# A change to a kernel

A Trainium2 kernel in raw Bass. Each change is traced through the code before it is run; then its result is given, and at the end why.

## The inputs

From the reference program:

~~~python
kernel_name = 'mk_macaron_d2_jaxref_r8_14e3b7'
~~~

The reference program's inputs, by name, type and shape:

~~~text
L0_attn_hidden_states: float32 [4, 512, 128]
L0_attn_attention_mask: float32 [4, 128]
L0_attn_rel_embeddings: float32 [64, 128]
L0_attn_Wq: float32 [128, 128]
L0_attn_bq: float32 [128]
L0_attn_Wk: float32 [128, 128]
L0_attn_bk: float32 [128]
L0_attn_Wv: float32 [128, 128]
L0_attn_bv: float32 [128]
L0_attn_Wo: float32 [128, 128]
L0_attn_bo: float32 [128]
L0_attn_ln_scale: float32 [128]
L0_attn_ln_bias: float32 [128]
L0_ffn_switch_w: float32 [128, 8]
L0_ffn_switch_b: float32 [8]
L0_ffn_w1: float32 [8, 128, 512]
L0_ffn_b1: float32 [8, 512]
L0_ffn_w2: float32 [8, 512, 128]
L0_ffn_b2: float32 [8, 128]
L1_attn_Wk: float32 [128, 128]
L1_attn_bk: float32 [128]
L1_attn_Wq: float32 [128, 128]
L1_attn_bq: float32 [128]
L1_attn_Wv: float32 [128, 128]
L1_attn_bv: float32 [128]
L1_attn_Wp: float32 [128, 128]
L1_attn_bp: float32 [128]
L1_ffn_signatures_raw: float32 [64, 128]
L1_ffn_knot_values: float32 [8]
L1_ffn_temperature: float32 [1]
L1_ffn_compress_w1: float32 [128, 32]
L1_ffn_compress_b1: float32 [32]
L1_ffn_compress_w2: float32 [32, 2]
L1_ffn_compress_b2: float32 [2]
L1_ffn_spline_w1: float32 [64, 2, 16]
L1_ffn_spline_b1: float32 [64, 16]
L1_ffn_spline_w2: float32 [64, 16, 1]
L1_ffn_spline_b2: float32 [64, 1]
L1_ffn_directions: float32 [64, 128]
L1_ffn_norm_gamma: float32 [128]
L1_ffn_norm_beta: float32 [128]
L1_ffn_output_scale: float32 [1]
~~~

## The kernel

This version passes the check below. Parts that the changes do not touch are left out, as marked.

~~~python
from contextlib import ExitStack, contextmanager
import numpy as np
import concourse.bass as bass
from concourse import mybir
F32 = mybir.dt.float32
BF16 = mybir.dt.bfloat16
I32 = mybir.dt.int32
ALU = mybir.AluOpType
ACT = mybir.ActivationFunctionType
AX = mybir.AxisListType
P = 128
B, S, D = 4, 512, 128
TILES = B * S // P
# ... lines 14 to 149 left out
def keep_busy(pe, bank, ident, x, count):
    for _ in range(count):
        pe.matmul(bank, ident[:, :], x[:, 0:4, :].rearrange("p t d -> p (t d)"), start=True, stop=True)
# ... lines 153 to 161 left out
def constants_phase(nc, ctx, x, x_dram, xs_dram):
    def sb(n, shape, dt=F32):
        return ctx.enter_context(nc.sbuf_tensor(f"c_{n}", shape, dt))
    c = {
        "ident": sb("ident", [P, P]),
# ... lines 167 to 185 left out
    with nc.Block() as block:
# ... lines 187 to 194 left out
        def _(dve):
            dve.memset(c["ident"][:, :], 1.0).then_inc(filled, 1)
# ... lines 197 to 203 left out
        def _(pool):
# ... lines 205 to 207 left out
            pool.affine_select(c["ident"][:, :], c["ident"][:, :], compare_op=ALU.is_equal, fill=0.0,
# ... lines 209 to 232 left out
def ffn_phase(nc, kept, name, x, arrivals, consts, w, scratch_dram, aside=None, late=None, closing=None):
    c = consts
    xs_dram, ys_dram = scratch_dram
    with ExitStack() as ctx:
        own_sems = []
        def sb(n, shape, dt=F32):
            return ctx.enter_context(nc.sbuf_tensor(f"{name}_{n}", shape, dt))
        def ps(n, shape, dt=F32):
            return ctx.enter_context(nc.psum_tensor(f"{name}_{n}", shape, dt))
# ... lines 242 to 244 left out
        def soft_dma_sem(n):
            return kept.enter_context(nc.semaphore(f"{name}_{n}"))
# ... lines 247 to 281 left out
        before = sb("before", [P, EXPERTS, EXPERTS])
# ... lines 283 to 299 left out
        psY = ps("psY", [P, 512])
        if closing:
            closing.prepare(sb, ps, sem, psT, late.ps)
        ys_banks = [psR[:, 0:P], psY[:, 0:P]]
        def ps_logits(g):
            return (psR, psY)[g % 2][:, 0:4 * EXPERTS].rearrange("p (t e) -> p t e", t=4)
# ... lines 306 to 315 left out
        scattered = soft_dma_sem("scattered")
# ... lines 317 to 338 left out
        with nc.Block() as block:
            @block.sync
            def _(sp):
# ... lines 342 to 380 left out
                sp.wait_ge(scattered, 16 * TILES)
# ... lines 382 to 394 left out
            def _(pool):
                pool.tensor_copy(xn[:, :, D:D + 1], c["token_ids"][:, :].unsqueeze(2)).then_inc(ids_set, 1)
                pool.wait_ge(ids_set, 1)
                for t in range(TILES):
                    if t % 4 == 0:
                        pool.wait_ge(pos_ready, t // 4 + 1)
                    pool.indirect_dma_start(
                        xs_dram[:, :], bass.IndirectOffsetOnAxis(ap=pos_i[:, t:t + 1], axis=0),
                        xn[:, t, 0:XS_COLS], None).then_inc(scattered, 16)
# ... lines 404 to 664 left out
            def _(pe):
                def turn_set(g):
                    for k in range(4):
                        t = 4 * g + k
                        pe.wait_ge(xn_ready, t + 1)
                        last = pe.transpose(psT[:, g % 2, k, :], xn[:, t, 0:D], c["ident"][:, :])
# ... lines 671 to 675 left out
                    last.then_inc(logits_ready, 1)
                def count(g):
                    pe.wait_ge(onehot_ready, g + 1)
                    if g >= 2:
                        pe.wait_ge(pos_ready, g - 1)
                    tiles = slice(4 * g, 4 * g + 4)
                    pe.matmul(ps_rank(g)[:, 0:4, :], c["earlier_b"][:, :], onehot_b[:, tiles, :], start=True, stop=False,
                              skip_group_check=True)
                    for k in range(4):
                        last = pe.matmul(ps_rank(g)[:, k + 1:5, :], c["ones_b"][:, :],
                                         onehot_b[:, 4 * g + k:4 * g + k + 1, :].broadcast_to((P, 4 - k, EXPERTS)),
                                         start=False, stop=(k == 3), skip_group_check=True)
                    last.then_inc(rank_ready, 1)
                if closing:
                    closing.turn(pe, 0)
                    closing.turn(pe, 1)
                    closing.project(pe, 0)
                    closing.turn(pe, 2)
                    closing.project(pe, 1)
                    closing.turn(pe, 3)
                    closing.project(pe, 2)
                    closing.project(pe, 3)
                    for g in range(2):
                        pe.wait_ge(closing.headsT_ready, g + 3)
                        turn_set(g)
                        if g == 0:
                            pe.wait_ge(switch_in, 32)
                        score(g)
                    count(0)
                    turn_set(2)
                    score(2)
                    count(1)
                    turn_set(3)
                    score(3)
                    count(2)
                    count(3)
                else:
                    turn_set(0)
                    pe.wait_ge(switch_in, 32)
                    score(0)
                    turn_set(1)
                    score(1)
                    turn_set(2)
                    count(0)
                    score(2)
                    turn_set(3)
                    count(1)
                    score(3)
                    count(2)
                    count(3)
                pe.wait_ge(weights_in, FFN_LOADS * 16)
                pe.wait_ge(pos_ready, 3)
                pe.transpose(psU[:, 0, 0, 0:EXPERTS * FC], b1[:, :], c["ident"][0:EXPERTS * FC, 0:EXPERTS * FC]).then_inc(b1_psum, 1)
                if aside:
                    aside.multiply(pe)
                pe.wait_ge(b1_ready, 1)
                def turn(s):
                    j = s % UNROLL
                    pe.wait_ge(xs_in[j], 16 * (turn_of(s) + 1))
                    if s >= 2:
                        pe.wait_ge(xsT_ready, s - 1)
                    pe.transpose(psT[:, s % 2, 0, :], xs[:, j, 0:D], c["ident"][:, :]).then_inc(xsT_psum, 1)
                def up(s):
                    j = s % UNROLL
                    pe.wait_ge(xsT_ready, s + 1)
                    pe.wait_ge(mine_in[j], 16 * (turn_of(s) + 1))
                    if s >= 2:
                        pe.wait_ge(h_ready, s - 1)
                    for k in range(FC):
                        last = pe.matmul(psU[:, s % 2, k, :], mine[:, j, k * P:(k + 1) * P], xsT[:, j, :],
                                         start=True, stop=True)
                    last.then_inc(up_ready, 1)
                def down(s):
                    j, row = s % UNROLL, rows.pop(s)
                    pe.wait_ge(h_ready, s + 1)
                    if s >= 2:
                        pe.wait_ge(ys_ready, s - 1)
                    for k in range(FC):
                        last = pe.matmul(ys_banks[s % 2], h[:, j, k, :], part_of(row, SLAB_W2 + k * D, D),
                                         start=(k == 0), stop=(k == FC - 1))
# ... lines 756 to 761 stand in the diff
                        if s - DOWN_LAG + OWNERS_AHEAD < SLOTS:
                            rows[s - DOWN_LAG + OWNERS_AHEAD] = packed_of(pe, s - DOWN_LAG + OWNERS_AHEAD)
                    if UP_LAG <= s < SLOTS + UP_LAG:
                        up(s - UP_LAG)
                    if s < SLOTS:
                        turn(s)
                if late:
                    late.multiply(pe)
        clear_semaphores(nc, own_sems + (closing.own_sems() if closing else []))
class AttentionWeights:
    LOADS = 8
    BLOCK_STORES = 2 * B + 2
    def __init__(self, nc, ctx, name, consts, w, dram):
        self.nc, self.name, self.w, self.dram, self.ident = nc, name, w, dram, consts["ident"]
        self.own_sems = []
        def sb(n, shape):
            return ctx.enter_context(nc.sbuf_tensor(f"{name}_{n}", shape, F32))
        def sem(n):
            self.own_sems.append(ctx.enter_context(nc.semaphore(f"{name}_{n}")))
            return self.own_sems[-1]
        self.wext, self.row_bias = sb("wext", [P, 2, EXT]), sb("row_bias", [P, BATCH_CHUNKS])
        self.wv, self.bv = sb("wv", [P, D]), sb("bv", [P, D])
        self.loaded, self.blocks_out, self.chain = sem("loaded"), sem("blocks_out"), sem("chain")
        self.w_turned, self.w_ready, self.pos_psum, self.pext_ready = (
            sem("w_turned"), sem("w_ready"), sem("pos_psum"), sem("pext_ready"))
        self.wext_psum, self.wext_copied, self.bias_psum, self.wext_ready = (
            sem("wext_psum"), sem("wext_copied"), sem("bias_psum"), sem("wext_ready"))
    @contextmanager
    def scratch(self):
        with ExitStack() as ctx:
            def sb(n, shape):
                return ctx.enter_context(self.nc.sbuf_tensor(f"{self.name}_{n}", shape, F32))
            self.wq, self.wk, self.rel = sb("wq", [P, D]), sb("wk", [P, D]), sb("rel", [2 * BUCKETS, D])
            self.bq, self.bk, self.own_head = sb("bq", [P, 1]), sb("bk", [P, 1]), sb("own_head", [P, HEADS])
            self.turned_w, self.pos = sb("turned_w", [P, 2 * D + 2 * BUCKETS]), sb("pos", [P, 2 * BUCKETS])
            self.pext = sb("pext", [P, 2, EXT])
            self.ps = ctx.enter_context(self.nc.psum_tensor(f"{self.name}_ps", [P, 2, S], F32))
            yield
    def load(self, sp):
        w = self.w
        for dst, src in ((self.wq, w["Wq"]), (self.wk, w["Wk"]), (self.rel, w["rel_embeddings"]), (self.own_head, w["own_head"]),
                         (self.bq, w["bq"].unsqueeze(1)), (self.bk, w["bk"].unsqueeze(1)), (self.wv, w["Wv"]),
                         (self.bv, w["bv"].unsqueeze(0).partition_broadcast(P))):
            sp.dma_start(dst[:, :], src).then_inc(self.loaded, 16)
    def store_blocks(self, sp, n):
        b, side = divmod(n, 2)
        dst = bass.AP(self.dram["stack"][side].tensor, MARGIN + (b * HEADS * 32 + 8) * FAR_PITCH,
                      [(32 * FAR_PITCH, HEADS), (FAR_PITCH, 24), (1, S)])
        src = bass.AP(self.w["block_rows"].tensor, side * 24 * S, [(0, HEADS), (S, 24), (1, S)])
        sp.dma_start(dst, src).then_inc(self.blocks_out, 16)
    def store_edges(self, sp):
        plain = self.w["block_rows"].tensor
        for side in range(2):
            gaps = TABLE_CHUNKS + 1
            sp.dma_start(bass.AP(self.dram["tab"][side].tensor, 0, [(CHUNK_SPAN, gaps), (TAB_SPAN, B), (1, MARGIN)]),
                         bass.AP(plain, 0, [(0, gaps), (0, B), (1, MARGIN)])).then_inc(self.blocks_out, 16)
    def multiply(self, pe):
        ident = self.ident
        pe.wait_ge(self.loaded, 16 * self.LOADS)
        pe.transpose(self.ps[:, 0, 0:D], self.wq[:, :], ident[:, :])
        pe.transpose(self.ps[:, 0, D:2 * D], self.wk[:, :], ident[:, :])
        pe.transpose(self.ps[:, 0, 2 * D:2 * D + 2 * BUCKETS], self.rel[:, :], ident[0:2 * BUCKETS, 0:2 * BUCKETS])\
            .then_inc(self.w_turned, 1)
        pe.wait_ge(self.w_ready, 1)
        pe.matmul(self.ps[:, 1, 0:2 * BUCKETS], self.wk[:, :], self.turned_w[:, 2 * D:], start=True, stop=True)\
            .then_inc(self.pos_psum, 1)
        pe.wait_ge(self.pext_ready, 1)
        for side in range(2):
            lhsT = self.turned_w[:, side * D:side * D + D]
            if side:
                pe.wait_ge(self.wext_copied, 1)
            pe.matmul(self.ps[:, 0, :], lhsT, self.pext[:, side, 0:S], start=True, stop=True).then_inc(self.wext_psum, 1)
            if side:
                pe.wait_ge(self.wext_ready, 1)
            pe.matmul(self.ps[:, 1, 0:EXT - S], lhsT, self.pext[:, side, S:], start=True, stop=True).then_inc(self.wext_psum, 1)
        pe.wait_ge(self.wext_copied, 2)
        for m in range(BATCH_CHUNKS):
            side, k = divmod(m, TABLE_CHUNKS + 1)
            last = pe.matmul(self.ps[:, 0, m:m + 1], self.pext[:, side, k * CHUNK:k * CHUNK + P], (self.bq, self.bk)[side][:, 0:1],
                             start=True, stop=True)
        last.then_inc(self.bias_psum, 1)
    def shape(self, dve):
# ... lines 844 to 857 left out
        dve.tensor_scalar(pext[:, 0, TABLE_ROWS:], self.ident[:, :], inv, None, ALU.mult)
        dve.tensor_copy(pext[:, 1, TABLE_ROWS:], self.ident[:, :]).then_inc(self.pext_ready, 1)
# ... lines 860 to 867 left out
class ClosingWeights:
    def __init__(self, nc, ctx, name, w):
        def sb(n):
            return ctx.enter_context(nc.sbuf_tensor(f"{name}_{n}", [P, D], F32))
# ... lines 872 to 879 left out
def relative_attend(nc, kept, name, x, xn, heads_out, consts, aside, closing, dram):
    c = consts
    ident = c["ident"]
    wext, row_bias, wv, bv = aside.wext, aside.row_bias, aside.wv, aside.bv
    with ExitStack() as ctx:
        own_sems = []
        def sb(n, shape, dt=F32):
            return ctx.enter_context(nc.sbuf_tensor(f"{name}_{n}", shape, dt))
        def ps(n, shape, dt=F32):
            return ctx.enter_context(nc.psum_tensor(f"{name}_{n}", shape, dt))
# ... lines 890 to 912 left out
        ps_t = ps("ps_t", [P, 2, T4, P])
# ... lines 914 to 985 left out
        with nc.Block() as block:
# ... lines 987 to 1128 left out
            def _(act):
# ... lines 1130 to 1132 left out
                def copy_xT(g):
                    act.wait_ge(xT_psum, g + 1)
                    nc.scalar.copy(xnT[:, 4 * g:4 * g + 4, :], ps_t[:, g % 2, :, :]).then_inc(xT_ready, 1)
# ... lines 1136 to 1154 left out
                def copy_turned(u):
                    act.wait_ge(turned_psum, u + 1)
                    nc.scalar.copy(probT[:, u // GROUP % 2, u % GROUP, :, :], ps_t[:, u % 2, :, :]).then_inc(copied_act, 1)
# ... lines 1158 to 1182 left out
            def _(dve):
# ... lines 1184 to 1215 left out
                def copy_turned(u):
                    dve.wait_ge(turned_psum, u + 1)
                    dve.tensor_copy(probT[:, u // GROUP % 2, u % GROUP, :, :], ps_t[:, u % 2, :, :]).then_inc(copied_dve, 1)
# ... lines 1219 to 1248 left out
            def _(pe):
                def turn_tokens(g):
                    for k in range(4):
                        t = 4 * g + k
                        pe.wait_ge(xn_ready, t + 1)
                        if g >= 2 and k == 0:
                            pe.wait_ge(xT_ready, g - 1)
                        last = pe.transpose(ps_t[:, g % 2, k, :], xn[:, t, :], ident[:, :])
                    last.then_inc(xT_psum, 1)
                def row_products(cn, bank):
                    b, m = cn // BATCH_CHUNKS, chunk_of(cn % BATCH_CHUNKS)
                    side, k = chunk_side(m)
                    n = chunk_rows(m)
                    pe.matmul(bank[0:n, :], wext[:, side, k * CHUNK:k * CHUNK + n],
                              xnT[:, T4 * b:T4 * b + T4, :].rearrange("p t q -> p (t q)"), start=True, stop=True).then_inc(tab_psum, 1)
                turn_tokens(0)
                pe.wait_ge(xT_ready, 1)
                pe.wait_ge(aside.wext_ready, 3)
                def early(cn):
                    if cn >= 4:
                        pe.wait_ge(rows_ready, cn - 3)
                    row_products(cn, ps_s[:, cn % 4, :])
                for cn in range(2 * TABLE_CHUNKS):
                    early(cn)
                for g in range(1, 4):
                    turn_tokens(g)
                for cn in range(2 * TABLE_CHUNKS, BATCH_CHUNKS):
                    early(cn)
                pe.wait_ge(xT_ready, 4)
                for cn in range(BATCH_CHUNKS, EARLY):
                    early(cn)
                for b in range(B):
                    if b >= 2:
                        pe.wait_ge(v_ready, b - 1)
                    for t in range(T4):
                        last = pe.matmul((ps_c, ps_g)[b % 2][:, t * P:t * P + P], xnT[:, T4 * b + t, :], wv[:, :], start=True, stop=True)
                    last.then_inc(v_psum, 1)
                pe.wait_ge(rows_ready, EARLY)
                pe.wait_ge(v_ready, B)
                def score(q):
                    n, t = divmod(q, T4)
                    if t == 0:
                        pe.wait_ge(tiles_in[n % 2], 32 * (n // 2) + 32)
                    if q:
                        pe.wait_ge(neg_ready, 4 * q)
                    for j in range(GROUP):
                        r = slice(32 * j, 32 * j + 32)
                        pe.matmul(ps_s[:, j, :], qs[r, n % 2, t * P:t * P + P], ks[r, n % 2, :], start=True, stop=True,
                                  tile_position=(32 * j, 0)).then_inc(scores_psum, 1)
                def turn(u):
                    q, j = divmod(u, GROUP)
                    pe.wait_ge(prob_ready, u + 1)
                    if j < 2:
                        if q:
                            pe.wait_ge(copied_dve, 2 * q - 1 + j)
                    else:
                        pe.wait_ge(copied_act, 2 * q - 1 + j)
                    for i in range(T4):
                        last = pe.transpose(ps_t[:, u % 2, i, :], prob[:, u % SLOTS_, i * P:(i + 1) * P], ident[:, :])
                    last.then_inc(turned_psum, 1)
                def weigh(q):
                    n, t = divmod(q, T4)
                    b, g = divmod(n, GROUPS)
                    pe.wait_ge(copied_act, 2 * q + 2)
                    pe.wait_ge(copied_dve, 2 * q + 2)
                    if q:
                        pe.wait_ge(headT_ready, q)
                    for i in range(T4):
                        for j in range(GROUP):
                            last = pe.matmul(ps_c[32 * j:32 * j + DH + 1, 0:P], v[:, T4 * b + i, GROUP * g + j, :],
                                             probT[:, q % 2, j, i, :], start=(i == 0), stop=(i == T4 - 1), tile_position=(0, 32 * j))
                    last.then_inc(weighed, 1)
                def turn_heads(q):
                    pe.wait_ge(headT_ready, q + 1)
                    if q:
                        pe.wait_ge(heads_ready, q)
                    pe.transpose(ps_g[:, 0:P], headT[:, :], ident[:, :]).then_inc(heads_turned, 1)
                for q in range(QUADS + 3):
                    if q < QUADS:
                        score(q)
                    if 3 <= q:
# ... lines 1330 to 1335 stand in the diff
                    if 2 <= q < QUADS + 2:
                        weigh(q - 2)
                    if 1 <= q <= QUADS:
                        turn(4 * (q - 1) + 2)
                        turn(4 * (q - 1) + 3)
                    if q in late:
                        if late[q] == EARLY + 1:
                            pe.wait_ge(rows_ready, late[q])
                        if 3 <= q:
                            pe.wait_ge(heads_ready, q - 2)
                        row_products(late[q], ps_g[:, :])
        clear_semaphores(nc, own_sems + aside.own_sems)
class AttentionClosing:
    def __init__(self, nc, ctx, name, x, consts, w):
        self.nc, self.name, self.x, self.c = nc, name, x, consts
        self.xn = ctx.enter_context(nc.sbuf_tensor(f"{name}_xn", [P, TILES, D], F32))
        self.heads = ctx.enter_context(nc.sbuf_tensor(f"{name}_heads", [P, T4, B * GROUPS, GROUP * DH], F32))
        self.weights = ClosingWeights(nc, ctx, f"{name}c", w)
    def prepare(self, sb, ps, sem, psT, second_bank):
        self.headsT, self.y = sb("headsT", [P, TILES, P]), sb("y", [P, TILES, D])
        self.scaled, self.gained = sb("scaled", [P, TILES, D]), sb("gained", [P, TILES, D])
        self.stats, self.mv = sb("y_stats", [P, TILES, 6]), sb("y_mv", [P, TILES, 2])
        self.newton = sb("y_newton", [P, 7, TILES])
        first_bank = ps("ps_y", [P, 512])
        self.psT = psT
        self.y_banks = [bank[:, :].rearrange("p (t d) -> p t d", t=T4) for bank in (first_bank, second_bank)]
        self.chain = sem("y_chain")
        self.turned, self.headsT_ready, self.y_psum, self.y_read = sem("heads_turned"), sem("headsT_ready"), sem("y_psum"), sem("y_read")
        self.var_ready, self.log_ready, self.std_ready, self.mean_ready = sem("y_var"), sem("y_log"), sem("y_std"), sem("y_mean")
        self.scaled_ready = sem("scaled_ready")
    def own_sems(self):
        return [self.weights.loaded, self.weights.shifted]
    def tiles(self, b):
        return slice(T4 * b, T4 * b + T4)
    def turn(self, pe, b):
        if b == 0:
            pe.wait_ge(self.weights.loaded, 16 * len(self.weights.transfers))
        if b >= 2:
            pe.wait_ge(self.headsT_ready, b - 1)
        for t in range(T4):
            last = pe.transpose(self.psT[:, b % 2, t, :],
                                self.heads[:, t, b * GROUPS:(b + 1) * GROUPS, :].rearrange("p g k -> p (g k)"), self.c["ident"][:, :])
        last.then_inc(self.turned, 1)
    def project(self, pe, b):
        pe.wait_ge(self.headsT_ready, b + 1)
        if b >= 2:
            pe.wait_ge(self.y_read, b - 1)
        for t in range(T4):
            last = pe.matmul(self.y_banks[b % 2][:, t, :], self.headsT[:, T4 * b + t, :], self.weights.wo[:, :], start=True, stop=True)
        last.then_inc(self.y_psum, 1)
    def copy_turned(self, act, b):
        act.wait_ge(self.turned, b + 1)
        self.nc.scalar.copy(self.headsT[:, self.tiles(b), :], self.psT[:, b % 2, :, :]).then_inc(self.headsT_ready, 1)
    def deviate(self, act, b):
        ts = self.tiles(b)
        act.wait_ge(self.var_ready, b + 1)
        self.nc.scalar.activation(self.newton[:, 0, ts], self.mv[:, ts, 1], ACT.Ln, bias=self.c["eps7"][:, 0:1]).then_inc(self.log_ready, 1)
        act.wait_ge(self.log_ready, b + 1)
        self.nc.scalar.activation(self.newton[:, 1, ts], self.newton[:, 0, ts], ACT.Exp, scale=-0.5).then_inc(self.std_ready, 1)
    def scale(self, act, b):
        act.wait_ge(self.mean_ready, b + 1)
        for t in range(T4 * b, T4 * b + T4):
            self.nc.scalar.activation(self.scaled[:, t, :], self.y[:, t, :], ACT.Identity, bias=self.newton[:, 6, t:t + 1],
                                      scale=self.newton[:, 5, t:t + 1]).then_inc(self.scaled_ready, 1)
    def start_vector(self, dve):
        self.done = chain_on(dve, self.chain)
        dve.wait_ge(self.weights.shifted, 2)
    def combine(self, dve, b):
        done, ts = self.done, self.tiles(b)
        dve.wait_ge(self.y_psum, b + 1)
        add = dve.tensor_tensor(self.y[:, ts, :], self.y_banks[b % 2], self.xn[:, ts, :], ALU.add).then_inc(self.y_read, 1)
        dve.wait_ge(self.y_read, b + 1)
        for t in range(T4 * b, T4 * b + T4):
            last = dve.bn_stats(self.stats[:, t, :], self.y[:, t, :])
        done(last)
        for t in range(T4 * b, T4 * b + T4):
            last = dve.bn_aggr(self.mv[:, t, :], self.stats[:, t, :])
        last.then_inc(self.var_ready, 1)
    def refine(self, dve, b):
        done, ts, newton, mv = self.done, self.tiles(b), self.newton, self.mv
# ... lines 1416 to 1427 left out
class LayerOneWeights:
    def __init__(self, nc, ctx, name, consts, spline, causal):
        self.nc, self.ident, self.segment_ids = nc, consts["ident"], consts["segment_ids"]
        self.own_sems = []
        def sb(n, shape):
            return ctx.enter_context(nc.sbuf_tensor(f"{name}_{n}", shape, F32))
# ... lines 1434 to 1482 left out
    def scratch(self):
        with self.nc.psum_tensor("l1w_ps", [P, S], F32) as ps:
# ... lines 1485 to 1489 left out
    def multiply(self, pe):
        pe.wait_ge(self.sigs_ready, 1)
        pe.transpose(self.ps[:, 0:SIGS], self.sigs[:, :], self.ident[0:SIGS, 0:SIGS])
        pe.transpose(self.ps[:, D:2 * D], self.w_v[:, :], self.ident[:, :])
        pe.transpose(self.ps[:, 2 * D:3 * D], self.b_v[:, :], self.ident[:, :]).then_inc(self.turned_psum, 1)
# ... lines 1495 to 1535 left out
def spline_phase(nc, name, x, consts, lw, out=None):
# ... lines 1537 to 1539 left out
    with ExitStack() as ctx:
        own_sems = []
        def sb(n, shape, dt=F32):
            return ctx.enter_context(nc.sbuf_tensor(f"{name}_{n}", shape, dt))
# ... lines 1544 to 1566 left out
        banks = ctx.enter_context(nc.psum_tensor(f"{name}_banks", [P, 8, 512], F32))
        psT = banks[:, 0:2, :].rearrange("p b (k q) -> p b k q", k=4)
        ps_scores = banks[:, 2:6, 0:4 * SCORES].rearrange("p b (k s) -> p b k s", k=4)
        ps_h = banks[:, 7, :]
        ps_comp = banks[:, 0, 0:2 * TILES].rearrange("p (k g o) -> p k g o", k=4, g=4)
        ps_hot = banks[0:SIGS, 6:8, :]
        ps_par = banks[:, :, :].rearrange("p b (k n) -> p (b k) n", k=2)[:, :, 0:PARAMS]
# ... lines 1574 to 1587 left out
        with nc.Block() as block:
# ... lines 1589 to 1751 left out
                pick_cluster(1)
                dve.wait_ge(sigs_ready, 1)
                calibrate(1, 0)
                choose(1, 0)
                mark_tiles(0)
                dve.wait_ge(comp_psum, 1)
                dve.tensor_tensor(comp_in[:, :, :].rearrange("p (g k) o -> p g k o", g=4), ps_comp.rearrange("p k g o -> p g k o"),
                                  lw.cb2[:, :].unsqueeze(1).unsqueeze(1).broadcast_to((P, 4, 4, 2)), ALU.add)\
                    .then_inc(comp_in_ready, 1)
                dve.wait_ge(sigs_ready, 2)
                calibrate(1, 1)
                choose(1, 1)
                mark_tiles(1)
                dve.wait_ge(comp_ready, 1)
                magnitude(0)
                move_along(0)
                magnitude(1)
                dve.wait_ge(std2_ready, 1)
                refine(0, newton2, mv2).then_inc(mean2_ready, 1)
                move_along(1)
                dve.wait_ge(x_shifted_ready, 4)
                dve.wait_ge(scaled_ready, HALF)
                close(range(HALF)).then_inc(x_ready, 1)
                dve.wait_ge(std2_ready, 2)
                dve.wait_ge(var2_ready, 2)
                refine(1, newton2, mv2).then_inc(mean2_ready, 1)
                for t in range(HALF + 4, TILES):
                    last = dve.tensor_scalar(scaled[:, t, :], y[:, t, :], mv2[:, t, 0:1], newton2[:, 5, t:t + 1], ALU.subtract, ALU.mult)
                done(last)
                done(close(range(HALF + 4, TILES)))
                dve.wait_ge(scaled_ready, HALF + 4)
                close(range(HALF, HALF + 4)).then_inc(x_ready, 1)
            @block.tensor
            def _(pe):
                def turn_tiles(g):
                    if g >= 2:
                        pe.wait_ge(xnT_ready, g - 1)
                    for k in range(4):
                        t = 4 * g + k
                        pe.wait_ge(*((xn_by_dve, t + 1) if t < HALF else (xn_by_act, t + 1 - HALF)))
                        last = pe.transpose(psT[:, g % 2, k, :], xn[:, t, :], c["ident"][:, :])
                    last.then_inc(xnT_psum, 1)
                def score(g):
                    pe.wait_ge(xnT_ready, g + 1)
                    for k in range(4):
                        last = pe.matmul(ps_scores[:, g, k, :], xnT[:, 4 * g + k, :], lw.score_w[:, :], start=True, stop=True)
                    last.then_inc(scores_ready, 1)
                def squeeze(g):
                    pe.matmul(ps_h[COMP * g:COMP * g + COMP, :], lw.cw1[:, :], xnT[:, 4 * g:4 * g + 4, :].rearrange("p k q -> p (k q)"),
                              start=True, stop=True, tile_position=(0, COMP * g)).then_inc(h_psum, 1)
                def compress():
                    pe.wait_ge(h_ready, 1)
                    for k in range(4):
                        last = pe.matmul(ps_comp[:, k, :, :].rearrange("p g o -> p (g o)"), hT[:, k, :],
                                         lw.cw2[:, :, :].rearrange("p g o -> p (g o)"), start=True, stop=True)
                    last.then_inc(comp_psum, 1)
                def turn_hots(g):
                    pe.wait_ge(*((h_ready, 1) if g < 2 else (hotT_ready, g - 1)))
                    pe.wait_ge(hot_ready, g // 2 + 1)
                    for k in range(4):
                        last = pe.transpose(ps_hot[:, g % 2, k * P:(k + 1) * P], tile_hot[:, 4 * g + k, :], c["ident"][:, :])
                    last.then_inc(hotT_psum, 1)
                def pick_parameters(g):
                    pe.wait_ge(hotT_ready, g + 1)
                    for t in range(4 * g, 4 * g + 4):
                        last = pe.matmul(ps_par[:, t, :], tile_hotT[:, t, :], lw.table[:, :], start=True, stop=True)
                        if t % 2:
                            last.then_inc(par_psum, 1)
                keep_busy(pe, banks[:, 6, :], c["ident"], x, 3)
                for g in range(2):
                    turn_tiles(g)
                score(0)
                score(1)
                squeeze(0)
                squeeze(1)
                for g in range(2, 4):
                    turn_tiles(g)
                score(2)
                score(3)
                squeeze(2)
# ... lines 1832 to 1838 stand in the diff
                turn_hots(0)
                turn_hots(1)
                pe.wait_ge(comp_in_ready, 1)
# ... lines 1842 to 1847 stand in the diff
                pick_parameters(2)
                pe.wait_ge(hotT_ready, 4)
                pick_parameters(3)
        clear_semaphores(nc, own_sems)
def causal_phase(nc, name, x, consts, lw):
    c = consts
    T = S // P
    with ExitStack() as ctx:
        own_sems = []
        def sb(n, shape, dt=F32):
            return ctx.enter_context(nc.sbuf_tensor(f"{name}_{n}", shape, dt))
        def ps(n, shape, dt=F32):
            return ctx.enter_context(nc.psum_tensor(f"{name}_{n}", shape, dt))
        def sem(n):
            own_sems.append(ctx.enter_context(nc.semaphore(f"{name}_{n}")))
            return own_sems[-1]
        xn, xnT = sb("xn", [P, TILES, D]), sb("xnT", [P, TILES, P])
        stats, mv = sb("stats", [P, TILES, 6]), sb("mv", [P, TILES, 2])
        newton = sb("newton", [P, 7, TILES])
        x_biased = sb("x_biased", [P, TILES, D])
        straight, crossed = sb("straight", [P, 2, S]), sb("crossed", [P, 2, S])
        kT, qT, v = sb("kT", [P, 2, S]), sb("qT", [P, 2, S]), sb("v", [P, 2, T, D])
        size, tail, soft = sb("size", [P, 2, S]), sb("tail", [P, 2, S]), sb("soft", [P, 2, S])
        weiT = sb("weiT", [P, 2, T, S])
        ps_turn = ps("ps_turn", [P, S])
        ps_kq = ps("ps_kq", [P, 4, S])
        ps_wei = ps("ps_wei", [P, 2, S])
        ps_out = ps("ps_out", [P, S])
        chain = sem("chain")
        var_ready, log_ready, std_ready, mean_ready = sem("var_ready"), sem("log_ready"), sem("std_ready"), sem("mean_ready")
        xn_by_dve, xn_by_act, xT_psum, xT_ready = sem("xn_by_dve"), sem("xn_by_act"), sem("xT_psum"), sem("xT_ready")
        kq_psum, kq_ready, v_psum, v_ready = sem("kq_psum"), sem("kq_ready"), sem("v_psum"), sem("v_ready")
        wei_psum, size_ready, tail_ready, soft_ready = sem("wei_psum"), sem("size_ready"), sem("tail_ready"), sem("soft_ready")
        wei_ready, wei_masked = sem("wei_ready"), sem("wei_masked")
        y_psum, y_added = sem("y_psum"), sem("y_added")
        x_biased_ready = sem("x_biased_ready")
        def batch(b):
            return slice(T * b, T * b + T)
        with nc.Block() as block:
            @block.scalar
            def _(act):
                def deviate(b):
                    act.wait_ge(var_ready, b + 1)
                    nc.scalar.activation(newton[:, 0, batch(b)], mv[:, batch(b), 1], ACT.Ln, bias=c["eps5"][:, 0:1]).then_inc(log_ready, 1)
                    act.wait_ge(log_ready, b + 1)
                    nc.scalar.activation(newton[:, 1, batch(b)], newton[:, 0, batch(b)], ACT.Exp, scale=-0.5).then_inc(std_ready, 1)
                def normalise(b):
                    act.wait_ge(mean_ready, b + 1)
                    for t in range(T * b, T * b + T):
                        nc.scalar.activation(xn[:, t, :], x[:, t, :], ACT.Identity, bias=newton[:, 6, t:t + 1],
                                             scale=newton[:, 5, t:t + 1]).then_inc(xn_by_act, 1)
                def copy_xT(b):
                    act.wait_ge(xT_psum, b + 1)
                    nc.scalar.copy(xnT[:, batch(b), :].rearrange("p t q -> p (t q)"), ps_turn[:, :]).then_inc(xT_ready, 1)
                def soften(b, j):
                    k, u = T * b + j, j % 2
                    cols = slice(P * j, S)
                    act.wait_ge(wei_psum, k + 1)
                    if k >= 2:
                        act.wait_ge(wei_ready, k - 1)
                    nc.scalar.activation(size[:, u, cols], ps_wei[:, u, cols], ACT.Abs).then_inc(size_ready, 1)
                    act.wait_ge(size_ready, k + 1)
                    nc.scalar.activation(tail[:, u, cols], size[:, u, cols], ACT.Exp, scale=-1.0).then_inc(tail_ready, 1)
                    act.wait_ge(tail_ready, k + 1)
                    nc.scalar.activation(soft[:, u, cols], tail[:, u, cols], ACT.Ln, bias=1.0).then_inc(soft_ready, 1)
                nc.scalar.preload_act_table_set("natural_log_exp_and_others")
                deviate(0)
                deviate(1)
                copy_xT(0)
                normalise(1)
                deviate(2)
                copy_xT(1)
                soften(0, 0)
                deviate(3)
                soften(0, 1)
                normalise(2)
                for b in range(B):
                    soften(b, 2)
                    soften(b, 3)
                    if b + 1 < B:
# ... lines 1928 to 2022 left out
            def _(pe):
                def turn(b):
                    if b:
                        pe.wait_ge(v_ready, b)
                    for t in range(T * b, T * b + T):
                        pe.wait_ge(*((xn_by_dve, t + 1) if b == 0 else (xn_by_act, t + 1 - T)))
                        last = pe.transpose(ps_turn[:, (t % T) * P:(t % T + 1) * P], xn[:, t, :], c["ident"][:, :])
# ... lines 2030 to 2060 left out
                keep_busy(pe, ps_out[:, :], c["ident"], x, 2)
# ... lines 2062 to 2094 left out
        closing = AttentionClosing(nc, ctx, "l0a", x, c, attention_w)
# ... lines 2096 to 2121 left out
~~~

## The check

Each version is built for the chip and then run in the instruction-level simulator with its race detector on. The run must end, and the outputs must be finite and agree with the reference within bounds. A version can fail by a data race, a semaphore race, a deadlock, NaN or inf, wrong values, a read of memory that it has not written, or a refusal by the build. The simulator fills memory that was never written with NaN and refuses most reads of bytes that still belong to an earlier tile.

## Change 1, to the kernel above

~~~diff
--- before.py
+++ after.py
@@ -756,6 +756,7 @@
                     last.then_inc(down_ready, 1)
                 pe.wait_ge(rows_ready, 1)
                 rows = {s: packed_of(pe, s) for s in range(OWNERS_AHEAD)}
+                keep_busy(pe, psY[:, :], c["ident"], x, 5 if closing else 8)
                 for s in range(SLOTS + DOWN_LAG):
                     if s >= DOWN_LAG:
                         down(s - DOWN_LAG)
@@ -1330,6 +1331,8 @@
                         if q - 1 in late:
                             pe.wait_ge(rows_ready, late[q - 1] + 1)
                         turn_heads(q - 3)
+                    if q == 1:
+                        keep_busy(pe, ps_t[:, 0, :, :].rearrange("p i k -> p (i k)"), ident, x, 10)
                     if 1 <= q <= QUADS:
                         turn(4 * (q - 1))
                         turn(4 * (q - 1) + 1)
@@ -1832,7 +1835,7 @@
                 squeeze(3)
                 pe.wait_ge(xnT_ready, 4)
                 pe.wait_ge(picks_ready, 1)
-                keep_busy(pe, banks[:, 6, :], c["ident"], x, 4)
+                keep_busy(pe, banks[:, 6, :], c["ident"], x, 2)
                 compress()
                 pe.wait_ge(picks_ready, 2)
                 keep_busy(pe, banks[:, 6, :], c["ident"], x, 4)
@@ -1842,6 +1845,7 @@
                 pe.wait_ge(picks_ready, 1)
                 pick_parameters(0)
                 pick_parameters(1)
+                keep_busy(pe, banks[:, 6, :], c["ident"], x, 2)
                 turn_hots(2)
                 turn_hots(3)
                 pe.wait_ge(picks_ready, 2)
~~~

### Trace

1. Hunks in order.
 - FFN `_(pe)`: new `keep_busy(pe, psY[:, :], c["ident"], x, 5 if closing else 8)` after the `rows` dict. It writes bank psY and reads ident and x tiles 0..3.
 - Attention loop: at q == 1, ten matmuls into `ps_t[:, 0, :, :]`, with the same reads.
 - Spline: the burst before `compress()` on bank 6 drops from 4 to 2.
 - Spline: a new burst of 2 into `banks[:, 6, :]` after `pick_parameters(1)`, before `turn_hots(2)`.
 - No semaphore is added or altered.

2. Operands. `keep_busy` issues `pe.matmul(bank, ident[:, :], x[:, 0:4, :]..., start=True, stop=True)`. The moving operand is 4*128 = 512 fp32 columns and the stationary operand is [128,128]. psY is [P, 512], exactly 2 KiB. `ps_t` is [P, 2, T4, P]; with T4 = 4 one index is 4*128*4 = 2048 bytes, one bank. `banks[:, 6, :]` is 512 columns. The Trainium skill's PSUM page allows one bank per matmul. All three output views are legal and contiguous. The names `psY`, `ps_t`, `banks`, `ident`, `x` and `closing` are in scope; `x` is a parameter of each phase.

3. FFN, psY: can a logits reader still be in the bank? `ps_logits(g)` puts g = 1 and g = 3 in psY. PE runs `count(3)` before the burst, which waits `onehot_ready` 4. The onehot of group 3 is derived from logits of group 3, so its selection read has ended. PE also passes `pe.wait_ge(b1_ready, 1)` and `pe.wait_ge(rows_ready, 1)`. The code that computes the gate values is left out, so whether it reads the logits in the bank later is not shown here.

4. FFN, psY afterwards. The first product there is `down(1)` into `ys_banks[1] = psY[:, 0:P]`, with `start=(k == 0)`. Five or eight earlier `start=True` writes leave stale data and bits. The k = 0 matmul clears the bank's bits and overwrites columns 0:128, and k > 0 adds to those. TensorE matmuls complete in program order, so the burst lands before `down(1)`. Its reader waits on `down_ready`, incremented only by `down`. The burst carries no increment, so counts stay: s = 0 uses psR, s = 1 psY, and s = 3 reuses psY after `ys_ready` 2. Values are unharmed.

5. FFN, x. Each `turn_set` waits `xn_ready` up to t + 1, through t = 15, before the burst. Tiles 0..3 were therefore loaded, and normalised from, before PE reads them. A later write of x for the residual would follow expert outputs, which follow `down_ready` and so the burst. Whether another engine edits x in place between normalisation and the combine is in lines left out.

6. Attention, `ps_t[:, 0]`. `turn_tokens` wrote index 0 for g = 0 and 2; `copy_xT(2)` reads index 0 and makes `xT_ready` 3. PE waits `pe.wait_ge(xT_ready, 4)` before the b loop, so ScalarE has left both banks. At q = 1, `score(1)` precedes the burst and `turn(0)` follows; at q = 0 no turn is issued. So no copy out of `ps_t` is pending: `copy_turned(0)` waits `turned_psum` 1, which `turn(0)` gives after the burst. The four transposes of `turn(0)` rewrite all 512 columns. At q = 2 and at the last q the burst is absent.

7. Attention, x: would a writer overlap? Printed attention PE work reads `xn`, and projection is added to `self.xn`. No printed line of this phase writes x.

8. Spline, shortened burst. Two fewer matmuls before `compress()` remove no wait and no increment; bank 6 receives nothing that is later read from it.

9. Spline, new burst on bank 6. `ps_hot[:, 0]` is bank 6 and `turn_hots(0)` filled it; its copy gives `hotT_ready` 1. `pick_parameters(0)` waits that, and `pick_parameters(1)` waits 2, so bank 6 is free. `ps_par` tile t lies in bank t // 2: groups 0 and 1 fill banks 0..3, group 2 banks 4 and 5, group 3 banks 6 and 7. Parameter readers at that moment are in banks 0..3, disjoint from 6. `turn_hots(2)` then overwrites the used part of bank 6, and tiles 12, 13 come only after `hotT_ready` 4.

10. Spline, x. This is TensorE's latest read of x in the phase. `close(range(HALF))` follows `magnitude(1)` and `move_along(1)` on VectorE, which by their names consume second-half parameters, produced after the burst; their waits are left out. The step behind `x_shifted_ready` is also left out. If it edits x in place, ordered only after the older burst, a race would follow; no printed line shows that.

11. Weighing. Banks and flags close on printed waits. The riskiest new access is the spline burst: its bank is closed by `pe.wait_ge(hotT_ready, g + 1)`, while its read of x rests partly on unseen lines. The forecast is a pass, with a data race on x as the remaining doubt.

Verdict before the run: it passes the check (chance of passing: 73 in 100).

### Result

The version passed the check. It also gave the right result on a Trainium2 chip.

## Why change 1 passed

A near version failed with a semaphore race:

~~~text
SemaphoreRace: PE (I-2976) waits for semaphore $140 l0f0_scattered >= 192, which can be met by Pool (I-782) (incremented it to 16), Pool (I-785) (incremented it to 32), Pool (I-788) (incremented it to 48), Pool (I-791) (incremented it to 64), Pool (I-795) (incremented it to 80), Pool (I-798) (incremented it to 96), Pool (I-801) (incremented it to 112), Pool (I-804) (incremented it to 128), Pool (I-808) (incremented it to 144), Pool (I-811) (incremented it to 160), Pool (I-814) (incremented it to 176), Pool (I-817) (incremented it to 192) and also by Pool (I-795) (incremented it to 80), Pool (I-798) (incremented it to 96), Pool (I-801) (incremented it to 112), Pool (I-804) (incremented it to  [cut]
~~~

From that version to this one:

~~~diff
--- before.py
+++ after.py
@@ -757,6 +757,5 @@
                 pe.wait_ge(rows_ready, 1)
                 rows = {s: packed_of(pe, s) for s in range(OWNERS_AHEAD)}
-                pe.wait_ge(scattered, 16 * (TILES - 4))
-                keep_busy(pe, psY[:, :], c["ident"], x, 4)
+                keep_busy(pe, psY[:, :], c["ident"], x, 5 if closing else 8)
                 for s in range(SLOTS + DOWN_LAG):
                     if s >= DOWN_LAG:
~~~

The bursts carry no increment and their results are never used, so only bank ownership, reads of `x`, and waits placed around them could break.

The near version shows one such wait. It paced a four-matmul burst with `pe.wait_ge(scattered, 16 * (TILES - 4))`. TILES is 4*512/128 = 16, so the wait asks for 192 of a final 256. Pool issues sixteen `indirect_dma_start` calls on that one semaphore, 16 each, and the printed loop has no wait on `scattered` between them. The message says 192 can be met by the set from I-782 to I-817 and also by another set beginning at I-795; the rest is cut. The rule is in the message, and the Trainium skill's DMA page agrees: DMAs in flight that share a semaphore can fill each other's counts.

This version drops the wait. In the printed lines `scattered` is then met by `sp.wait_ge(scattered, 16 * TILES)`, the whole 256, which only all sixteen DMAs can give.

The burst itself is safe in psY as far as the printed lines show: `count(3)` has waited `onehot_ready` 4, and `down(1)` restarts the bank with `start=(k == 0)`. The near run reported no conflict on psY, but it stopped at the semaphore. That its burst would misread data was not run; the burst reads no scattered rows.

The trace in hindsight. The forecast was right. Steps 3 and 4 decide the first hunk: psY's logits are read before the burst as far as `onehot_ready` shows, and `down(1)` clears the bank. Steps 6 and 9 do the same for `ps_t` and bank 6. Step 11's statement that banks close on printed waits claims more for psY than step 3, which leaves the gate-value reads open.

The trace noted that no semaphore is added, but never considered `scattered`. Steps 3, 5 and 10 left gate-value reads, writes of `x` and the effect of `x_shifted_ready` to unprinted lines, and step 10 also leaned on function names. The pass settles these for the simulator's race detector; the chip run shows a right result, not the absence of every race.

To carry over. When a filler burst is added to a PE stream, check each bank's last reader and next `start=True` write, and check any wait used to pace it: a partial count on a semaphore shared by several DMAs in flight does not name which have finished.
